# A change to a kernel

A Trainium2 kernel in raw Bass. Each change is traced through the code before it is run; then its result is given, and at the end why.

## The inputs

The reference program's inputs, by name, type and shape:

~~~text
L0_attn_x: float32 [2, 512, 256]
L0_attn_Wq: float32 [256, 256]
L0_attn_bq: float32 [256]
L0_attn_Wk: float32 [256, 256]
L0_attn_bk: float32 [256]
L0_attn_Wv: float32 [256, 256]
L0_attn_bv: float32 [256]
L0_ffn_gate_w: float32 [64, 256]
L0_ffn_w_gate_up: float32 [64, 352, 256]
L0_ffn_w_down: float32 [64, 256, 176]
L0_ffn_ws_gate_up: float32 [704, 256]
L0_ffn_ws_down: float32 [256, 352]
~~~

## The kernel

This version passes the check below. Parts that the changes do not touch are left out, as marked.

~~~python
from contextlib import ExitStack
import concourse.bass as bass
from concourse import mybir
P = 128
T, H = 1024, 256
NC = T // P
E, TOPK, F = 64, 6, 176
FS = 352
HEADS, D = 8, 32
HG = P // D
NG = H // P
SEQ_CHUNKS = 4
ROW = H + E
EXTRA = 2
TILES = E + EXTRA
RING = 16
TILE_BITS = 7
F1 = P
F2 = F - F1
W1C = 2 * 2 * F + H
ACC_ROWS = T + P
BIG = 3.0e38
UNCHOSEN = 4096.0
SKIP = 4096
C32 = {}
_at = 0
for _n, _w in (("ident", P), ("mask8", 8), ("padrow", 1), ("iota_e", E), ("iota_s", P), ("hmask", HG),
               ("gc", NG), ("bdmask", P), ("kscale", H), ("qscale", NG * P), ("decay", HEADS * P)):
    C32[_n] = (_at, _at + _w)
    _at += _w
C32W = _at
C32_LATE = C32["hmask"][0]
LATE = 4
AHEAD = 8
FIRST_LOADS = 12
WARM_UP = 14
PACE = 3
LOOP_PACE = 2
C16 = {}
_at = 0
for _n, _w in (("tri", P), ("ones", P), ("place", 240), ("tok", NC * E), ("tokc", NC)):
# ... lines 42 to 44 left out
def build(nc, x, wq, wkv, bq, bkv, gate, sgu, sdn, w1, w2, c32, c16, out):
    f32, f16, i32 = mybir.dt.float32, mybir.dt.float16, mybir.dt.int32
    ALU = mybir.AluOpType
    ACT = mybir.ActivationFunctionType
    AX = mybir.AxisListType.X
    table = nc.dram_tensor("table", [T, ROW], f32, kind="Internal").ap()
    acc = [nc.dram_tensor(f"acc{k}", [ACC_ROWS, H], f32, kind="Internal").ap() for k in range(2)]
    with ExitStack() as ctx:
        def sb(name, shape, dt=f32):
            return ctx.enter_context(nc.sbuf_tensor(name, shape, dt))
        def sem(name):
            return ctx.enter_context(nc.semaphore(name))
        k32 = sb("k32", [P, C32W])
        k16 = sb("k16", [P, C16W], f16)
        def c_32(n):
            return k32[:, C32[n][0]:C32[n][1]]
        def c_16(n):
            return k16[:, C16[n][0]:C16[n][1]]
        ident = c_32("ident")
        def slab(name, words):
            return sb(name, [P, words])
        def view(s, at, *dims, dt=f32):
            n = 1
            for d in dims:
                n *= d
            v = s[:, at:at + n * mybir.dt.size(dt) // 4]
            if dt != f32:
                v = v.bitcast(dt)
            names = "abcd"[:len(dims)]
            return v.rearrange(f"p ({' '.join(names)}) -> p {' '.join(names)}", **dict(zip(names, dims)))
# ... lines 75 to 79 left out
        qT = view(x_slab, 0, NG, T)
# ... lines 81 to 90 left out
        LG = NC * (E + 2)
        NE = NC * E
# ... lines 93 to 96 left out
        exm = view(route, 2 * LG + NE, NC, E)
        rank_i = sb("rank_i", [P, NE], i32)
        digits = slab("digits", AHEAD * ROW)
        qT_lo = view(digits, 0, NG, T)
        lo_i = view(digits, 0, NE, dt=i32)
        hi_i = view(digits, NE, NE, dt=i32)
        lo_h = view(digits, 2 * NE, NE, dt=f16)
# ... lines 104 to 106 left out
        state = view(route, 0, 2, NG, P)
# ... lines 108 to 134 left out
        with nc.sbuf_tensor("w1_ring", [P, RING * W1C], f32) as ring:
            w1_sb = view(ring, 0, RING, W1C)
        with nc.sbuf_tensor("first_slots", [P, FIRST_LOADS * W1C], f32), \
                nc.sbuf_tensor("xn_hi", [P, NG, T], f32) as xn_hi, nc.sbuf_tensor("xn_lo0", [P, T], f32) as xn_lo0:
            pass
        qsT = sb("qsT", [P, NG, T])
        kT_hi, kT_lo = sb("kT_hi", [P, NG, T]), sb("kT_lo", [P, NG, T])
        sact_hi, sact_lo = sb("sact_hi", [P, 3, T]), sb("sact_lo", [P, 3, T])
        qbd_hi, qbd_lo = sb("qbd_hi", [P, 2, HG, P]), sb("qbd_lo", [P, 2, HG, P])
        sdn_hi = sb("sdn_hi", [P, 3, H])
        slab("end_of_ring", RING * W1C - 3 * NG * T - 6 * T - 4 * HG * P - 3 * H)
        q_round = kT_lo
        with nc.sbuf_tensor("first_w2_slots", [P, FIRST_LOADS * H], f32), \
                nc.sbuf_tensor("wkv_lo", [P, NG, 2 * H], f32) as wkv_lo:
            pass
        w2_slab = slab("w2_slab", RING * H)
        w2_sb = view(w2_slab, 0, RING, H)[0:F2]
        ks = view(w2_slab, 0, NC, H)
        stmp = view(w2_slab, NC * H, 2, 512)
        pT = view(w2_slab, NC * H + 1024, 2, HG * P)
        gcol = sb("gcol", [P, AHEAD], i32)
        scol = sb("scol", [P, 8], i32)
        rows = view(digits, 0, AHEAD, ROW)
# ... lines 158 to 160 left out
        sdn_lo = xT_both[:, 0:3, :]
# ... lines 162 to 164 left out
        with nc.sbuf_tensor("xn_lo1", [P, T], f32) as xn_lo1:
# ... lines 166 to 168 left out
        kv = sb("kv", [P, NC, 2 * H])
        with nc.sbuf_tensor("one_hots", [P, 24 * NE // 2], f32) as hots:
            lo_hot = view(hots, 0, NC * 8, 16, 8, dt=f16)
            hi_hot = view(hots, 16 * NE // 2, 8, NC, E, dt=f16)
        with nc.sbuf_tensor("routed_sums", [P, 2 * NC * H], f32) as sums:
# ... lines 174 to 176 left out
        w_lo = view(w_split, 4 * 4 * F, 2, 4 * F)
        sgu_sb = sb("sgu_sb", [P, NG, 2 * FS])
        res = sb("res", [P, 2, H])
        ps = [ctx.enter_context(nc.psum_tensor(f"ps{b}", [P, 512], f32)) for b in range(8)]
        x_in = [sem(f"x_in{n}") for n in range(4)]
        ident_in = sem("ident_in")
        c16_in = sem("c16_in")
# ... lines 184 to 220 left out
        late_in = sem("late_in")
        acc_in, x_again_in = sem("acc_in"), sem("x_again_in")
        sgu_ps, stmp_sb = sem("sgu_ps"), sem("stmp_sb")
        kvb_ready, qs_ready, ks_ready = sem("kvb_ready"), sem("qs_ready"), sem("ks_ready")
        prod_sb, shi_sb, slo_sb = sem("prod_sb"), sem("shi_sb"), sem("slo_sb")
        q_rounded, q_low, sdn_hi_ready, sdn_lo_ready = (
            sem("q_rounded"), sem("q_low"), sem("sdn_hi_ready"), sem("sdn_lo_ready"))
        qhi_sb, qlo_sb = sem("qhi_sb"), sem("qlo_sb")
        kT_ps, kT_a, kT_v = sem("kT_ps"), sem("kT_a"), sem("kT_v")
        s_ps, p_sb = sem("s_ps"), sem("p_sb")
        o_ps, st_ps, st_sb = sem("o_ps"), sem("st_ps"), sem("st_sb")
        xab_ready, res_sb = sem("xab_ready"), sem("res_sb")
# ... lines 233 to 237 left out
        acc_v = [a.rearrange("(c p) h -> p c h", p=P) for a in acc]
        def rr(ap):
            return ap.bitcast(mybir.dt.float32r)
        def bc(ap, shape):
            return ap.unsqueeze(2).to_broadcast(shape)
        ov_steps = sem("ov_steps")
        LO_POOL = 3
        LISTED = (8, 12)
        def fetched_at(k):
            if k < RING - AHEAD:
                return k
            return k - LATE if RING - AHEAD <= k - LATE < RING + EXTRA - AHEAD else None
# ... lines 250 to 262 left out
            def load_expert(slot, e):
                sp.dma_start(w1_sb[:, slot, :], w1[e, :, :]).then_inc(w_in[slot], 16)
                sp.dma_start(w2_sb[:, slot, :], w2[e, :, :]).then_inc(w_in[slot], 16)
# ... lines 266 to 322 left out
        def _(pool):
# ... lines 324 to 332 left out
            G = nc.gpsimd
# ... lines 334 to 355 left out
            def gather(r):
                pool.indirect_dma_start(
                    out=rows[:, r, :], out_offset=None, in_=table,
                    in_offset=bass.IndirectOffsetOnAxis(ap=gcol[:, r:r + 1], axis=0),
                    bounds_check=T - 1, oob_is_err=False).then_inc(rows_in[r], 16)
            def scatter(k):
                pool.indirect_dma_start(
                    out=acc[k % 2], out_offset=bass.IndirectOffsetOnAxis(ap=scol[:, k % 8:k % 8 + 1], axis=0),
                    in_=y[:, k % 4, :], in_offset=None, compute_op=ALU.add).then_inc(acc_done[k % 2], 16)
# ... lines 365 to 367 left out
            def fetch(t, k):
                pool.wait_ge(gcol_ready, t + 2)
                pool.sem_inc(pool_waited, 1)
                gather(k % AHEAD)
            def store(t, k):
                pool.wait_ge(y_sb, t + 1)
                pool.wait_ge(scol_ready, t + 1)
                pool.wait_ge(acc_done[k % 2], (t - k) * 8 + 16 * (k // 2 + 1))
                pool.sem_inc(pool_waited, 1)
                scatter(k)
# ... lines 378 to 388 left out
            with pool.If(n_ov > 0):
                with pool.Fori(0, n_ov) as j:
                    pool.wait_ge(ov_idx_ready, j + 1)
                    pool.sem_inc(pool_waited, 1)
                    pool.indirect_dma_start(
                        out=rows[:, 0, :], out_offset=None, in_=table,
                        in_offset=bass.IndirectOffsetOnAxis(ap=ov_idx[:, 0:1], axis=0),
                        bounds_check=T - 1, oob_is_err=False).then_inc(ov_rows_in, 16)
                    pool.wait_ge(y_sb, j + (TILES + 1))
                    pool.wait_ge(acc_done[0], j * 16 + 16 * (TILES // 2 + 1))
# ... lines 399 to 401 left out
                        in_=y[:, 0, :], in_offset=None, compute_op=ALU.add).then_inc(acc_done[0], 16)
            pool.wait_ge(y_ps, n_ov + TILES)
            pool.sem_inc(pool_waited, 1)
            pool.wait_ge(q_rounded, 1)
            for g in range(NG):
                ins = G.tensor_tensor(qT_lo[:, g, :], qT[:, g, :], q_round[:, g, :], ALU.subtract)
                ins.then_inc(q_low, 1)
            pool.wait_ge(sdn_hi_ready, 2)
            G.tensor_tensor(rr(sdn_lo[:, 0:2, :]), sdn_sb[:, 0:2, :], sdn_hi[:, 0:2, :], ALU.subtract)\
                .then_inc(sdn_lo_ready, 1)
            last = FS - 2 * P
            G.tensor_tensor(rr(sdn_lo[0:last, 2, :]), sdn_sb[0:last, 2, :], sdn_hi[0:last, 2, :], ALU.subtract)\
                .then_inc(sdn_lo_ready, 1)
            pool.wait_ge(late_in, 32)
            pool.wait_ge(q_low, NG)
            def q_low_heads(u):
                c, g = u // 2, u % 2
                if u >= 2:
                    pool.wait_ge(s_ps, u - 1)
                G.tensor_tensor(rr(qbd_lo[:, u % 2, :, :]),
                                qT_lo[:, g, c * P:(c + 1) * P].unsqueeze(1).to_broadcast([P, HG, P]),
                                bc(c_32("hmask"), [P, HG, P]), ALU.mult).then_inc(qlo_sb, 1)
            def low_product(n):
                rows_n = P if n % 3 < 2 else last
                cols = slice((n // 3) * 512, (n // 3 + 1) * 512)
                pool.wait_ge(shi_sb, n + 1)
                G.tensor_tensor(rr(sact_lo[0:rows_n, n % 3, cols]), sprod[0:rows_n, n % 2, :],
                                sact_hi[0:rows_n, n % 3, cols], ALU.subtract).then_inc(slo_sb, 1)
            for n in range(5):
                low_product(n)
                if n in (1, 2):
                    q_low_heads(n - 1)
            for c in range(NC):
                if c < NC - 1:
                    q_low_heads(2 * c + 2)
                    q_low_heads(2 * c + 3)
                if c == 0:
                    low_product(5)
                    pool.wait_ge(acc_in, 32)
                    pool.wait_ge(x_again_in, 32)
                G.tensor_tensor(acc_sb[1][:, c, :], acc_sb[1][:, c, :], acc_sb[0][:, c, :], ALU.add)\
                    .then_inc(pool_step, 1)
                pool.wait_ge(pool_step, c + 1)
# ... lines 445 to 447 left out
        def _(act_e):
            act_e.wait_ge(var_ready, 1)
            nc.scalar.activation(rs[:, 1, :], rs[:, 0, :], ACT.Sqrt).then_inc(std_ready, 1)
            for n in range(2):
                act_e.wait_ge(xnT_ps, n + 1)
                nc.scalar.copy(xnT[:, 0, n * 512:(n + 1) * 512], ps[n][:]).then_inc(xnT_a, 1)
            for k, ready in enumerate((xnT_a, xnT_v)):
                act_e.wait_ge(ready, 2)
                nc.scalar.copy(rr(xn_hi[:, k, :]), xnT[:, k, :]).then_inc(xhi_ready, 1)
            act_e.wait_ge(wkv_in, 16)
            nc.scalar.copy(rr(wkv_hi), wkv_sb[:]).then_inc(wkv_hi_ready, 1)
            act_e.wait_ge(shifted_ready, 1)
            for c in range(NC):
# ... lines 461 to 474 left out
            def split_w(i, k):
                t = i * RING + k
                act_e.wait_ge(w_in[k % RING], i * 32 + 32 * (k // RING + 1))
                if not (isinstance(t, int) and t < 4):
                    act_e.wait_ge(gu_ps, t - 3)
                nc.scalar.copy(rr(w_hi[:, k % 4, :]), w1_sb[:, k % RING, 0:4 * F]).then_inc(whi_sb, 1)
            def evac_xT(t, k):
                act_e.wait_ge(xT_ps, t + 1)
                if not (isinstance(t, int) and t < 2):
                    act_e.wait_ge(gu_ps, t - 1)
                nc.scalar.copy(rr(xT[:, k % 2, :]), ps[k % 2][:, 0:H]).then_inc(xT_sb, 1)
            def silu(t, k):
                act_e.wait_ge(gu_ps, t + 1)
                if not (isinstance(t, int) and t < 2):
                    act_e.wait_ge(act_sb, t - 1)
                nc.scalar.activation(sg[:, k % 2, :], ps[2 + k % 2][:, 0:F], ACT.Silu).then_inc(sg_sb, 1)
            def evac_aT(t, k):
                act_e.wait_ge(aT_ps, t + 1)
                if not (isinstance(t, int) and t < 2):
                    act_e.wait_ge(y_ps, t - 1)
                nc.scalar.copy(aT[:, k % 2, :], ps[4 + k % 2][:, 0:2 * P]).then_inc(aT_sb, 1)
            def evac_y(t, k, first):
                act_e.wait_ge(y_ps, t + 1)
                if not first:
                    act_e.wait_ge(acc_done[k % 2], (t - k) * 8 + 16 * (k // 2))
                nc.scalar.copy(y[:, k % 4, :], ps[6 + k % 2][:, 0:H]).then_inc(y_sb, 1)
# ... lines 501 to 511 left out
            def expert_act(i, k, ahead=3):
                t = i * RING + k
                if not (isinstance(t, int) and t < 2):
                    evac_y(t - 2, k - 2, isinstance(t, int) and t < 6)
                if ahead >= 3:
                    split_w(i, k + 3)
                if ahead >= 1:
                    silu(t + 1, k + 1)
                if ahead >= 2:
                    evac_xT(t + 2, k)
                evac_aT(t, k)
# ... lines 523 to 533 left out
            with act_e.If(n_ov > 0):
                with act_e.Fori(0, n_ov) as j:
                    act_e.wait_ge(ov_w_in, j * 32 + 32)
                    nc.scalar.copy(rr(w_hi[:, 0, :]), w1_sb[:, 0, 0:4 * F]).then_inc(whi_sb, 1)
                    act_e.wait_ge(xT_ps, j + (TILES + 1))
                    nc.scalar.copy(rr(xT[:, 0, :]), ps[0][:, 0:H]).then_inc(xT_sb, 1)
                    act_e.wait_ge(gu_ps, j + (TILES + 1))
                    nc.scalar.activation(sg[:, 0, :], ps[2][:, 0:F], ACT.Silu).then_inc(sg_sb, 1)
                    act_e.wait_ge(aT_ps, j + (TILES + 1))
                    nc.scalar.copy(aT[:, 0, :], ps[4][:, 0:2 * P]).then_inc(aT_sb, 1)
                    act_e.wait_ge(y_ps, j + (TILES + 1))
                    act_e.wait_ge(acc_done[0], j * 16 + 16 * (TILES // 2 + 1))
                    nc.scalar.copy(y[:, 0, :], ps[6][:, 0:H]).then_inc(y_sb, 1)
            act_e.wait_ge(y_ps, n_ov + TILES)
            nc.scalar.copy(rr(q_round[:]), qT[:]).then_inc(q_rounded, 1)
            act_e.wait_ge(shared_in, 64)
            last = FS - 2 * P
            nc.scalar.copy(rr(sdn_hi[:, 0:2, :]), sdn_sb[:, 0:2, :]).then_inc(sdn_hi_ready, 1)
            nc.scalar.copy(rr(sdn_hi[0:last, 2, :]), sdn_sb[0:last, 2, :]).then_inc(sdn_hi_ready, 1)
            def high_product(n):
                rows_n = P if n % 3 < 2 else last
                act_e.wait_ge(prod_sb, n + 1)
                nc.scalar.copy(rr(sact_hi[0:rows_n, n % 3, (n // 3) * 512:(n // 3 + 1) * 512]),
                               sprod[0:rows_n, n % 2, :]).then_inc(shi_sb, 1)
            def q_high_heads(u):
                c, g = u // 2, u % 2
                if u >= 2:
                    act_e.wait_ge(s_ps, u - 1)
                for h in range(HG):
                    ins = nc.scalar.activation(rr(qbd_hi[:, u % 2, h, :]), qT[:, g, c * P:(c + 1) * P], ACT.Identity,
                                               scale=c_32("hmask")[:, h:h + 1])
                ins.then_inc(qhi_sb, 1)
            act_e.wait_ge(late_in, 32)
            for n in range(6):
                act_e.wait_ge(sgu_ps, n + 1)
                if n >= 2:
                    act_e.wait_ge(prod_sb, n - 1)
                rows_n = P if n % 3 < 2 else last
                nc.scalar.activation(stmp[0:rows_n, n % 2, :], ps[(n % 2) * 2][0:rows_n, :], ACT.Silu)\
                    .then_inc(stmp_sb, 1)
                if n >= 1:
                    high_product(n - 1)
                if n in (1, 2):
                    q_high_heads(n - 1)
                if n in (3, 4):
                    half = n - 3
                    act_e.wait_ge(kT_ps, half + 1)
                    for g in range(NG):
                        nc.scalar.copy(rr(kT_hi[:, g, half * 512:(half + 1) * 512]), ps[4 + 2 * g + half][:])\
                            .then_inc(kT_a, 1)
            for u in range(2, 2 * NC):
                q_high_heads(u)
                if u == 2:
                    high_product(5)
        @block.vector
        def _(dve):
            step = [0]
            def link(ins):
                step[0] += 1
                ins.then_inc(dve_step, 1)
                dve.wait_ge(dve_step, step[0])
            V = nc.vector
# ... lines 596 to 609 left out
            for c in range(NC):
                V.tensor_scalar(tab[:, c, 0:H], x_sb[:, c, :], mv[:, c, 0:1], rs[:, 2, c:c + 1],
                                ALU.subtract, ALU.mult).then_inc(xn_ready, 1)
            V.memset(lg[:, :, E:E + 2], BIG)
            V.memset(ov_ones[:], 1.0)
# ... lines 615 to 659 left out
            def indices(lst, tmp, g_out, s_out):
                V.tensor_scalar(tmp[0], lst, 0.0, float(SKIP + 1), ALU.is_equal, ALU.mult)
                link(V.tensor_scalar(tmp[1], lst, 0.0, c_32("padrow"), ALU.is_equal, ALU.mult))
                V.scalar_tensor_tensor(g_out, lst, -1.0, tmp[0], ALU.add, ALU.add)
                return V.scalar_tensor_tensor(s_out, lst, -1.0, tmp[1], ALU.add, ALU.add)
# ... lines 665 to 675 left out
            def gate_up(t, k, comb):
                dve.wait_ge(sg_sb, t + 1)
                if not (isinstance(t, int) and t < 2):
                    dve.wait_ge(aT_ps, t - 1)
                V.scalar_tensor_tensor(act[:, k % 2, 0:F], ps[2 + k % 2][:, F:2 * F], comb, sg[:, k % 2, :],
                                       ALU.mult, ALU.mult).then_inc(act_sb, 1)
            def w_low(t, k):
                dve.wait_ge(whi_sb, t + 1)
                if not (isinstance(t, int) and t < 2):
                    dve.wait_ge(gu_ps, t - 1)
                V.tensor_tensor(rr(w_lo[:, k % 2, :]), w1_sb[:, k % RING, 0:4 * F], w_hi[:, k % 4, :],
                                ALU.subtract).then_inc(wlo_sb, 1)
            def x_low(t, k):
                dve.wait_ge(xT_sb, t + 1)
                V.tensor_tensor(rr(xT_lo[:, k % 2, :]), ps[k % 2][:, 0:H], xT[:, k % 2, :], ALU.subtract)\
                    .then_inc(xlo_sb, 1)
            def extra_expert(n, chained):
                chained(V.tensor_scalar(ov_one[:, n, :], ov[:, 1, :], ov_j[:], None, ALU.is_gt))
                chained(V.scalar_tensor_tensor(ov_one[:, n, :], ov[:, 2, :], ov_j[:], ov_one[:, n, :],
                                               ALU.is_le, ALU.mult))
                chained(V.tensor_tensor(ov[:, 3, :], ov_one[:, n, :], c_32("iota_e"), ALU.mult))
                chained(V.tensor_reduce(ov_s[:, 0:1], ov[:, 3, :], AX, ALU.add))
                V.tensor_copy(ov_e[:, n:n + 1], ov_s[0:1, 0:1]).then_inc(ov_expert_ready, 1)
            def extra_base(n, chained):
                chained(V.tensor_tensor(ov[:, 3, :], ov_one[:, n, :], ov[:, 2, :], ALU.mult))
                chained(V.tensor_reduce(ov_s[:, 1:2], ov[:, 3, :], AX, ALU.add))
                chained(V.scalar_tensor_tensor(ov_first[:, n:n + 1], ov_s[:, 1:2], float(-P), ov_base[:],
                                               ALU.mult, ALU.add))
                V.tensor_scalar(ov_j[:], ov_j[:], 1.0, None, ALU.add)
                chained(V.tensor_scalar(ov_base[:], ov_base[:], float(P), None, ALU.add))
            def extra_select(n, chained):
                chained(V.tensor_tensor(ov_sel[:], rank_f[:].rearrange("p (c e) -> p c e", e=E),
                                        ov_one[:, n, :].unsqueeze(1).to_broadcast([P, NC, E]), ALU.mult))
            def extra_place(n, chained):
                chained(V.tensor_reduce(ov_rank[:], ov_sel[:], AX, ALU.add))
                chained(V.tensor_scalar(ov_adj[:], ov_rank[:], ov_first[:, n:n + 1], None, ALU.subtract))
            def hot_half(n):
                part, shape = slice(n * (NC // 2), (n + 1) * (NC // 2)), [P, NC // 2, P]
                return V.tensor_tensor(ov_hot[:, part, :], c_32("iota_s").unsqueeze(1).to_broadcast(shape),
                                       bc(ov_adj[:, part], shape), ALU.is_equal)
            def extra_hot(n, chained):
                hot_half(0)
            def extra_hot_rest(n, chained):
                hot_half(1).then_inc(ov_hot_ready, 1)
            def extra_weight(r, n, chained):
                chained(V.tensor_tensor(ov_comb[:], rows[:, r, H:ROW], ov_one[:, n, :], ALU.mult))
                chained(V.tensor_reduce(ov_s[:, 4:5], ov_comb[:], AX, ALU.add))
            def extra_indices(n, bank):
                dve.wait_ge(ov_list_ps, n + 1)
                lst = bank[:, H:H + 1]
                link(indices(lst, (ov_t[:, 0:1], ov_t[:, 1:2]), gidx[:, E + n:E + n + 1], sidx[:, E + n:E + n + 1]))
# ... lines 727 to 775 left out
                def olink(ins):
                    count[0] += 1
                    ins.then_inc(ov_steps, 1)
                    dve.wait_ge(ov_steps, j * OV_LINKS + count[0])
# ... lines 780 to 784 left out
                olink(V.tensor_scalar(ov_t[:, 1:2], lst, 0.0, c_32("padrow"), ALU.is_equal, ALU.mult))
# ... lines 786 to 797 left out
            OV_LINKS = 14
            with dve.If(n_ov > 0):
                with dve.Fori(0, n_ov) as j:
                    ov_body(j)
            dve.wait_ge(late_in, 32)
            def bias_kv(c):
                V.tensor_tensor(kv[:, c, :], kv[:, c, :], bkv_sb[:], ALU.add).then_inc(kvb_ready, 1)
            dve.wait_ge(kv_sb, NC)
            dve.wait_ge(q_sb, 4)
# ... lines 807 to 810 left out
            for n in range(6):
# ... lines 812 to 816 left out
                if n >= 2:
                    dve.wait_ge(slo_sb, n - 1)
                V.tensor_tensor(sprod[0:rows_n, n % 2, :], ps[(n % 2) * 2 + 1][0:rows_n, :], stmp[0:rows_n, n % 2, :],
                                ALU.mult).then_inc(prod_sb, 1)
                if n < 2:
                    for f in extra[4 + 2 * n:6 + 2 * n]:
                        f()
                    if n == 1:
                        dve.wait_ge(kvb_ready, NC)
                        for c in range(NC):
                            V.tensor_tensor(ks[:, c, :], kv[:, c, 0:H], c_32("kscale"), ALU.mult).then_inc(ks_ready, 1)
                elif n in (3, 4):
                    dve.wait_ge(q_low, NG)
                    half = n - 3
                    for g in range(NG):
                        dve.wait_ge(kT_a, NG * half + g + 1)
                        part = slice(half * 512, (half + 1) * 512)
                        V.tensor_tensor(rr(kT_lo[:, g, part]), ps[4 + 2 * g + half][:], kT_hi[:, g, part],
                                        ALU.subtract).then_inc(kT_v, 1)
                elif n == 2:
                    for g in range(NG):
                        V.tensor_tensor(qsT[:, g, :].rearrange("p (c i) -> p c i", i=P),
                                        qT[:, g, :].rearrange("p (c i) -> p c i", i=P),
                                        c_32("qscale")[:, g * P:(g + 1) * P].unsqueeze(1).to_broadcast([P, NC, P]),
                                        ALU.mult).then_inc(qs_ready, 1)
            n_state = 0
            for u in range(2 * NC):
                c, g = u // 2, u % 2
                dve.wait_ge(s_ps, u + 1)
                if u >= 2:
                    dve.wait_ge(o_ps, u - 1)
                V.tensor_tensor(pT[:, u % 2, :], ps[u % 2][:],
                                c_32("decay")[:, g * HG * P:(g + 1) * HG * P], ALU.mult).then_inc(p_sb, 1)
                if u >= 2 and u % 2 == 0:
                    finish = c - 1
                    dve.wait_ge(xab_ready, finish + 1)
                    dve.wait_ge(o_ps, 2 * (finish + 1))
                    if finish >= 2:
                        dve.wait_ge(out_done[finish % 2], 16 * (finish // 2))
                    V.tensor_tensor(res[:, finish % 2, :], ps[4 + finish % 2][:, 0:H], acc_sb[1][:, finish, :],
                                    ALU.add).then_inc(res_sb, 1)
                if c % SEQ_CHUNKS < SEQ_CHUNKS - 1:
                    m = c % SEQ_CHUNKS
                    n_state += 1
                    dve.wait_ge(st_ps, n_state)
                    if m == 0:
                        V.tensor_tensor(state[:, 0, g, :], ps[6 + n_state % 2][:, 0:P], c_32("bdmask"), ALU.mult)\
                            .then_inc(st_sb, 1)
                    else:
                        dve.wait_ge(st_sb, n_state - 1)
                        link(V.tensor_tensor(st_t[:], ps[6 + n_state % 2][:, 0:P], c_32("bdmask"), ALU.mult))
                        V.scalar_tensor_tensor(state[:, m % 2, g, :], state[:, (m - 1) % 2, g, :],
                                               c_32("gc")[:, g:g + 1], st_t[:], ALU.mult, ALU.add).then_inc(st_sb, 1)
            dve.wait_ge(xab_ready, NC)
            dve.wait_ge(o_ps, 2 * NC)
            dve.wait_ge(out_done[(NC - 1) % 2], 16 * ((NC - 1) // 2))
            V.tensor_tensor(res[:, (NC - 1) % 2, :], ps[4 + (NC - 1) % 2][:, 0:H], acc_sb[1][:, NC - 1, :],
                            ALU.add).then_inc(res_sb, 1)
        @block.tensor
        def _(pe):
# ... lines 877 to 897 left out
            def q_unit(m):
                g, n = m // 2, m % 2
                if m >= 2:
                    pe.wait_ge(q_sb, m - 1)
                for k in range(NG):
                    ins = mm(ps[m % 2][:], wq_sb[:, k, g * P:(g + 1) * P], xnT[:, k, n * 512:(n + 1) * 512],
                             start=(k == 0), stop=(k == NG - 1))
                ins.then_inc(q_ps, 1)
# ... lines 906 to 922 left out
            def kv_chunk(c):
                if c >= 4:
                    pe.wait_ge(kv_sb, c - 3)
                part = slice(c * P, (c + 1) * P)
                for k in range(NG):
                    passes = ((xn_hi[:, k, part], wkv_hi), (xn_lo[k][:, part], wkv_hi), (xn_hi[:, k, part], wkv_lo))
                    for n, (a, b) in enumerate(passes):
                        ins = mm(ps[c % 4][:], rr(a), rr(b[:, k, :]), start=(k == 0 and n == 0),
                                 stop=(k == NG - 1 and n == 2))
                ins.then_inc(kv_ps, 1)
# ... lines 933 to 948 left out
            def trans_x(t, k, rows_sem, rows_val, r):
                pe.wait_ge(rows_sem, rows_val)
                if not (isinstance(t, int) and t < 2):
                    pe.wait_ge(xlo_sb, t - 1)
                for h in range(NG):
                    ins = nc.tensor.transpose(ps[k % 2][:, h * P:(h + 1) * P], rows[:, r, h * P:(h + 1) * P], ident)
                ins.then_inc(xT_ps, 1)
# ... lines 956 to 969 left out
            def trans_act(t, k):
                pe.wait_ge(act_sb, t + 1)
                if not (isinstance(t, int) and t < 2):
                    pe.wait_ge(aT_sb, t - 1)
                for h in range(2):
                    ins = nc.tensor.transpose(ps[4 + k % 2][:, h * P:(h + 1) * P],
                                              act[:, k % 2, h * P:(h + 1) * P], ident)
                ins.then_inc(aT_ps, 1)
            def token_list(bank):
                for c in range(NC):
                    ins = mm(bank[:, H:H + 1], ov_hot[:, c, :], k16[:, C16["tokc"][0] + c:C16["tokc"][0] + c + 1],
                             start=(c == 0), stop=(c == NC - 1))
                ins.then_inc(ov_list_ps, 1)
            def down(t, k, slot, listed=None):
                if not (isinstance(t, int) and t < 2):
                    pe.wait_ge(y_sb, t - 1)
                if listed is not None:
                    pe.wait_ge(ov_hot_ready, listed + 1)
                    token_list(ps[6 + k % 2])
                pe.wait_ge(aT_sb, t + 1)
                mm(ps[6 + k % 2][:, 0:H], aT[:, k % 2, 0:P], w1_sb[:, slot, 4 * F:W1C], start=True, stop=False)
                mm(ps[6 + k % 2][:, 0:H], aT[0:F2, k % 2, P:2 * P], w2_sb[0:F2, slot, :],
                   start=False, stop=True).then_inc(y_ps, 1)
# ... lines 993 to 997 left out
            def expert_pe(i, k, ahead=2, first=False, listed=None):
                t = i * RING + k
                if ahead >= 1:
                    k1 = k + 1
                    gate_up(t + 1, k1, k1 % RING, w_in[k1 % RING], i * 32 + 32 * (k1 // RING + 1))
                if ahead >= 2:
                    k2 = k + 2
                    trans_x(t + 2, k2, rows_in[k2 % AHEAD], i * (16 * (RING // AHEAD)) + 16 * (k2 // AHEAD + 1),
                            k2 % AHEAD)
                trans_act(t, k)
                if not first:
                    down(t - 1, k - 1, (k - 1) % RING, listed)
# ... lines 1010 to 1030 left out
            for m in range(6):
                n, f = m // 3, m % 3
                fw = P if f < 2 else FS - 2 * P
                if m in (3, 4):
# ... lines 1035 to 1038 left out
                    for c in range(4 * half, 4 * half + 4):
                        for g in range(NG):
                            ins = nc.tensor.transpose(ps[4 + 2 * g + half][:, (c % 4) * P:(c % 4 + 1) * P],
                                                      kv[:, c, g * P:(g + 1) * P], ident)
                    ins.then_inc(kT_ps, 1)
                if m >= 2:
                    pe.wait_ge(prod_sb, m - 1)
                else:
                    pe.wait_ge(y_sb, TILES)
                for o in range(2):
                    for k in range(NG):
                        ins = mm(ps[(m % 2) * 2 + o][0:fw, :], sgu_sb[:, k, o * FS + f * P:o * FS + f * P + fw],
                                 xnT[:, k, n * 512:(n + 1) * 512], start=(k == 0), stop=(k == NG - 1))
                ins.then_inc(sgu_ps, 1)
            def scores(u):
                c, g = u // 2, u % 2
                if u >= 2:
                    pe.wait_ge(p_sb, u - 1)
                else:
                    pe.wait_ge(prod_sb, 5)
                pe.wait_ge(qhi_sb, u + 1)
                pe.wait_ge(qlo_sb, u + 1)
                passes = ((kT_hi, qbd_hi), (kT_lo, qbd_hi), (kT_hi, qbd_lo))
                for n, (a, b) in enumerate(passes):
                    ins = mm(ps[u % 2][:], rr(a[:, g, c * P:(c + 1) * P]),
                             rr(b[:, u % 2, :, :].rearrange("p h i -> p (h i)")), start=(n == 0), stop=(n == 2))
                ins.then_inc(s_ps, 1)
            pe.wait_ge(kT_a, 2 * NG)
            pe.wait_ge(kT_v, 2 * NG)
            pe.wait_ge(qs_ready, NG)
            pe.wait_ge(ks_ready, NC)
            scores(0)
            n_state = 0
            for u in range(2 * NC):
                c, g, m = u // 2, u % 2, (u // 2) % SEQ_CHUNKS
                bank = ps[4 + c % 2]
                if u + 1 < 2 * NC:
                    scores(u + 1)
                if m < SEQ_CHUNKS - 1:
                    n_state += 1
                    if n_state >= 3:
                        pe.wait_ge(st_sb, n_state - 2)
                    mm(ps[6 + n_state % 2][:, 0:P], ks[:, c, g * P:(g + 1) * P], kv[:, c, H + g * P:H + (g + 1) * P],
                       start=True, stop=True).then_inc(st_ps, 1)
                if g == 0:
                    if c == 0:
                        pe.wait_ge(sdn_lo_ready, 2)
                    if c % 4 == 0:
                        pe.wait_ge(slo_sb, 3 if c < 4 else 6)
                    if c >= 2:
                        pe.wait_ge(res_sb, c - 1)
                    for f in range(3):
                        fw = P if f < 2 else FS - 2 * P
                        for n, (a, b) in enumerate(((sact_hi, sdn_hi), (sact_lo, sdn_hi), (sact_hi, sdn_lo))):
                            mm(bank[:, 0:H], rr(a[0:fw, f, c * P:(c + 1) * P]), rr(b[0:fw, f, :]),
                               start=(f == 0 and n == 0), stop=False)
                if m > 0:
                    pe.wait_ge(st_sb, (c // SEQ_CHUNKS) * 2 * (SEQ_CHUNKS - 1) + 2 * (m - 1) + g + 1)
                    mm(bank[:, g * P:(g + 1) * P], qsT[:, g, c * P:(c + 1) * P], state[:, (m - 1) % 2, g, :],
                       start=False, stop=False)
                pe.wait_ge(p_sb, u + 1)
                for h in range(HG):
                    at = g * P + h * D
                    ins = mm(bank[:, at:at + D], pT[:, u % 2, h * P:(h + 1) * P], kv[:, c, H + at:H + at + D],
                             start=False, stop=(h == HG - 1 and g == 1))
                ins.then_inc(o_ps, 1)
def _constants():
    import numpy as np
    p = np.arange(P)
    betas = np.linspace(np.log2(1.0 / 32.0), np.log2(1.0 / 512.0), HEADS).astype(np.float32)
    g = (np.float32(1.0) - np.exp2(betas).astype(np.float32)).astype(np.float64)
    a = {}
    a["ident"] = np.eye(P)
    a["mask8"] = (p[:, None] % 8 == np.arange(8)[None, :])
    a["padrow"] = (T + 1 + p)[:, None]
    a["iota_e"] = np.tile(np.arange(E), (P, 1))
    a["iota_s"] = np.tile(np.arange(P), (P, 1))
    a["hmask"] = (p[:, None] // D == np.arange(HG)[None, :])
    head = np.arange(NG)[None, :] * HG + p[:, None] // D
    a["gc"] = g[head] ** P
    a["bdmask"] = (p[:, None] // D == p[None, :] // D)
    a["kscale"] = g[np.arange(H)[None, :] // D] ** (P - 1 - p)[:, None]
    a["qscale"] = (g[head][:, :, None] ** (p + 1)[None, None, :]).reshape(P, NG * P)
    diff = p[None, None, :] - p[:, None, None]
    a["decay"] = np.where(diff >= 0, g[None, :, None] ** np.maximum(diff, 0), 0.0).reshape(P, HEADS * P)
    c32 = np.concatenate([np.asarray(a[n], np.float32) for n in C32], 1)
    b = {}
    b["tri"] = (p[:, None] < p[None, :])
    b["ones"] = np.ones((P, P))
    b["place"] = (np.arange(240)[None, :] - 112 == p[:, None] // 8)
    tok = np.arange(NC)[None, :] * P + p[:, None] + 1
    b["tok"] = np.repeat(tok, E, axis=1)
    b["tokc"] = tok
    c16 = np.concatenate([np.asarray(b[n], np.float16) for n in C16], 1)
    return c32, c16
def kernel(**inputs):
# ... lines 1135 to 1138 left out
    def halves(w):
        return np.ascontiguousarray(w.reshape(NG, P, -1).transpose(1, 0, 2))
# ... lines 1141 to 1158 left out
    args = [nc.dram_tensor(f"in_{n}", a.shape, mybir.dt.from_np(a.dtype), kind="ExternalInput").ap()
            for n, a in arrays.items()]
    out = nc.dram_tensor("out", (T, H), mybir.dt.float32, kind="ExternalOutput").ap()
# ... lines 1162 to 1165 left out
~~~

## The check

Each version is built for the chip and then run in the instruction-level simulator with its race detector on. The run must end, and the outputs must be finite and agree with the reference within bounds. A version can fail by a data race, a semaphore race, a deadlock, NaN or inf, wrong values, a read of memory that it has not written, or a refusal by the build. The simulator fills memory that was never written with NaN and refuses most reads of bytes that still belong to an earlier tile.

## Change 1, to the kernel above

~~~diff
--- before.py
+++ after.py
@@ -24,12 +24,11 @@
 SKIP = 4096
 C32 = {}
 _at = 0
-for _n, _w in (("ident", P), ("mask8", 8), ("padrow", 1), ("iota_e", E), ("iota_s", P), ("hmask", HG),
-               ("gc", NG), ("bdmask", P), ("kscale", H), ("qscale", NG * P), ("decay", HEADS * P)):
+for _n, _w in (("ident", P), ("mask8", 8), ("padrow", 1), ("iota_e", E), ("iota_s", P), ("gc", NG), ("bdmask", P), ("kscale", H), ("qscale", NG * P), ("decay", HEADS * P)):
     C32[_n] = (_at, _at + _w)
     _at += _w
 C32W = _at
-C32_LATE = C32["hmask"][0]
+C32_LATE = C32["gc"][0]
 LATE = 4
 AHEAD = 8
 FIRST_LOADS = 12
@@ -97,7 +96,6 @@
         exm = view(route, 2 * LG + NE, NC, E)
         rank_i = sb("rank_i", [P, NE], i32)
         digits = slab("digits", AHEAD * ROW)
-        qT_lo = view(digits, 0, NG, T)
         lo_i = view(digits, 0, NE, dt=i32)
         hi_i = view(digits, NE, NE, dt=i32)
         lo_h = view(digits, 2 * NE, NE, dt=f16)
@@ -138,12 +136,11 @@
                 nc.sbuf_tensor("xn_hi", [P, NG, T], f32) as xn_hi, nc.sbuf_tensor("xn_lo0", [P, T], f32) as xn_lo0:
             pass
         qsT = sb("qsT", [P, NG, T])
-        kT_hi, kT_lo = sb("kT_hi", [P, NG, T]), sb("kT_lo", [P, NG, T])
+        kT = sb("kT", [P, NG, T])
         sact_hi, sact_lo = sb("sact_hi", [P, 3, T]), sb("sact_lo", [P, 3, T])
-        qbd_hi, qbd_lo = sb("qbd_hi", [P, 2, HG, P]), sb("qbd_lo", [P, 2, HG, P])
         sdn_hi = sb("sdn_hi", [P, 3, H])
-        slab("end_of_ring", RING * W1C - 3 * NG * T - 6 * T - 4 * HG * P - 3 * H)
-        q_round = kT_lo
+        pT = sb("pT", [P, 4, HG * P])
+        slab("end_of_ring", RING * W1C - 2 * NG * T - 6 * T - 3 * H - 4 * HG * P)
         with nc.sbuf_tensor("first_w2_slots", [P, FIRST_LOADS * H], f32), \
                 nc.sbuf_tensor("wkv_lo", [P, NG, 2 * H], f32) as wkv_lo:
             pass
@@ -151,7 +148,6 @@
         w2_sb = view(w2_slab, 0, RING, H)[0:F2]
         ks = view(w2_slab, 0, NC, H)
         stmp = view(w2_slab, NC * H, 2, 512)
-        pT = view(w2_slab, NC * H + 1024, 2, HG * P)
         gcol = sb("gcol", [P, AHEAD], i32)
         scol = sb("scol", [P, 8], i32)
         rows = view(digits, 0, AHEAD, ROW)
@@ -177,7 +173,8 @@
         w_lo = view(w_split, 4 * 4 * F, 2, 4 * F)
         sgu_sb = sb("sgu_sb", [P, NG, 2 * FS])
         res = sb("res", [P, 2, H])
-        ps = [ctx.enter_context(nc.psum_tensor(f"ps{b}", [P, 512], f32)) for b in range(8)]
+        banks = ctx.enter_context(nc.psum_tensor("ps", [P, 8, 512], f32))
+        ps = [banks[:, b, :] for b in range(8)]
         x_in = [sem(f"x_in{n}") for n in range(4)]
         ident_in = sem("ident_in")
         c16_in = sem("c16_in")
@@ -223,9 +220,7 @@
         sgu_ps, stmp_sb = sem("sgu_ps"), sem("stmp_sb")
         kvb_ready, qs_ready, ks_ready = sem("kvb_ready"), sem("qs_ready"), sem("ks_ready")
         prod_sb, shi_sb, slo_sb = sem("prod_sb"), sem("shi_sb"), sem("slo_sb")
-        q_rounded, q_low, sdn_hi_ready, sdn_lo_ready = (
-            sem("q_rounded"), sem("q_low"), sem("sdn_hi_ready"), sem("sdn_lo_ready"))
-        qhi_sb, qlo_sb = sem("qhi_sb"), sem("qlo_sb")
+        sdn_hi_ready, sdn_lo_ready = sem("sdn_hi_ready"), sem("sdn_lo_ready")
         kT_ps, kT_a, kT_v = sem("kT_ps"), sem("kT_a"), sem("kT_v")
         s_ps, p_sb = sem("s_ps"), sem("p_sb")
         o_ps, st_ps, st_sb = sem("o_ps"), sem("st_ps"), sem("st_sb")
@@ -402,43 +397,23 @@
                         in_=y[:, 0, :], in_offset=None, compute_op=ALU.add).then_inc(acc_done[0], 16)
             pool.wait_ge(y_ps, n_ov + TILES)
             pool.sem_inc(pool_waited, 1)
-            pool.wait_ge(q_rounded, 1)
-            for g in range(NG):
-                ins = G.tensor_tensor(qT_lo[:, g, :], qT[:, g, :], q_round[:, g, :], ALU.subtract)
-                ins.then_inc(q_low, 1)
             pool.wait_ge(sdn_hi_ready, 2)
             G.tensor_tensor(rr(sdn_lo[:, 0:2, :]), sdn_sb[:, 0:2, :], sdn_hi[:, 0:2, :], ALU.subtract)\
                 .then_inc(sdn_lo_ready, 1)
             last = FS - 2 * P
             G.tensor_tensor(rr(sdn_lo[0:last, 2, :]), sdn_sb[0:last, 2, :], sdn_hi[0:last, 2, :], ALU.subtract)\
                 .then_inc(sdn_lo_ready, 1)
-            pool.wait_ge(late_in, 32)
-            pool.wait_ge(q_low, NG)
-            def q_low_heads(u):
-                c, g = u // 2, u % 2
-                if u >= 2:
-                    pool.wait_ge(s_ps, u - 1)
-                G.tensor_tensor(rr(qbd_lo[:, u % 2, :, :]),
-                                qT_lo[:, g, c * P:(c + 1) * P].unsqueeze(1).to_broadcast([P, HG, P]),
-                                bc(c_32("hmask"), [P, HG, P]), ALU.mult).then_inc(qlo_sb, 1)
             def low_product(n):
                 rows_n = P if n % 3 < 2 else last
                 cols = slice((n // 3) * 512, (n // 3 + 1) * 512)
                 pool.wait_ge(shi_sb, n + 1)
                 G.tensor_tensor(rr(sact_lo[0:rows_n, n % 3, cols]), sprod[0:rows_n, n % 2, :],
                                 sact_hi[0:rows_n, n % 3, cols], ALU.subtract).then_inc(slo_sb, 1)
-            for n in range(5):
+            for n in range(6):
                 low_product(n)
-                if n in (1, 2):
-                    q_low_heads(n - 1)
-            for c in range(NC):
-                if c < NC - 1:
-                    q_low_heads(2 * c + 2)
-                    q_low_heads(2 * c + 3)
-                if c == 0:
-                    low_product(5)
-                    pool.wait_ge(acc_in, 32)
-                    pool.wait_ge(x_again_in, 32)
+            pool.wait_ge(acc_in, 32)
+            pool.wait_ge(x_again_in, 32)
+            for c in range(NC):
                 G.tensor_tensor(acc_sb[1][:, c, :], acc_sb[1][:, c, :], acc_sb[0][:, c, :], ALU.add)\
                     .then_inc(pool_step, 1)
                 pool.wait_ge(pool_step, c + 1)
@@ -545,7 +520,6 @@
                     act_e.wait_ge(acc_done[0], j * 16 + 16 * (TILES // 2 + 1))
                     nc.scalar.copy(y[:, 0, :], ps[6][:, 0:H]).then_inc(y_sb, 1)
             act_e.wait_ge(y_ps, n_ov + TILES)
-            nc.scalar.copy(rr(q_round[:]), qT[:]).then_inc(q_rounded, 1)
             act_e.wait_ge(shared_in, 64)
             last = FS - 2 * P
             nc.scalar.copy(rr(sdn_hi[:, 0:2, :]), sdn_sb[:, 0:2, :]).then_inc(sdn_hi_ready, 1)
@@ -555,15 +529,6 @@
                 act_e.wait_ge(prod_sb, n + 1)
                 nc.scalar.copy(rr(sact_hi[0:rows_n, n % 3, (n // 3) * 512:(n // 3 + 1) * 512]),
                                sprod[0:rows_n, n % 2, :]).then_inc(shi_sb, 1)
-            def q_high_heads(u):
-                c, g = u // 2, u % 2
-                if u >= 2:
-                    act_e.wait_ge(s_ps, u - 1)
-                for h in range(HG):
-                    ins = nc.scalar.activation(rr(qbd_hi[:, u % 2, h, :]), qT[:, g, c * P:(c + 1) * P], ACT.Identity,
-                                               scale=c_32("hmask")[:, h:h + 1])
-                ins.then_inc(qhi_sb, 1)
-            act_e.wait_ge(late_in, 32)
             for n in range(6):
                 act_e.wait_ge(sgu_ps, n + 1)
                 if n >= 2:
@@ -573,18 +538,11 @@
                     .then_inc(stmp_sb, 1)
                 if n >= 1:
                     high_product(n - 1)
-                if n in (1, 2):
-                    q_high_heads(n - 1)
                 if n in (3, 4):
                     half = n - 3
                     act_e.wait_ge(kT_ps, half + 1)
-                    for g in range(NG):
-                        nc.scalar.copy(rr(kT_hi[:, g, half * 512:(half + 1) * 512]), ps[4 + 2 * g + half][:])\
-                            .then_inc(kT_a, 1)
-            for u in range(2, 2 * NC):
-                q_high_heads(u)
-                if u == 2:
-                    high_product(5)
+                    nc.scalar.copy(kT[:, 0, half * 512:(half + 1) * 512], ps[4 + half][:]).then_inc(kT_a, 1)
+            high_product(5)
         @block.vector
         def _(dve):
             step = [0]
@@ -826,13 +784,9 @@
                         for c in range(NC):
                             V.tensor_tensor(ks[:, c, :], kv[:, c, 0:H], c_32("kscale"), ALU.mult).then_inc(ks_ready, 1)
                 elif n in (3, 4):
-                    dve.wait_ge(q_low, NG)
                     half = n - 3
-                    for g in range(NG):
-                        dve.wait_ge(kT_a, NG * half + g + 1)
-                        part = slice(half * 512, (half + 1) * 512)
-                        V.tensor_tensor(rr(kT_lo[:, g, part]), ps[4 + 2 * g + half][:], kT_hi[:, g, part],
-                                        ALU.subtract).then_inc(kT_v, 1)
+                    dve.wait_ge(kT_ps, half + 1)
+                    V.tensor_copy(kT[:, 1, half * 512:(half + 1) * 512], ps[6 + half][:]).then_inc(kT_v, 1)
                 elif n == 2:
                     for g in range(NG):
                         V.tensor_tensor(qsT[:, g, :].rearrange("p (c i) -> p c i", i=P),
@@ -840,14 +794,17 @@
                                         c_32("qscale")[:, g * P:(g + 1) * P].unsqueeze(1).to_broadcast([P, NC, P]),
                                         ALU.mult).then_inc(qs_ready, 1)
             n_state = 0
-            for u in range(2 * NC):
-                c, g = u // 2, u % 2
-                dve.wait_ge(s_ps, u + 1)
-                if u >= 2:
-                    dve.wait_ge(o_ps, u - 1)
-                V.tensor_tensor(pT[:, u % 2, :], ps[u % 2][:],
-                                c_32("decay")[:, g * HG * P:(g + 1) * HG * P], ALU.mult).then_inc(p_sb, 1)
-                if u >= 2 and u % 2 == 0:
+            for c in range(NC):
+                dve.wait_ge(s_ps, c + 1)
+                for g in range(NG):
+                    u = 2 * c + g
+                    if u >= 4:
+                        dve.wait_ge(o_ps, u - 3)
+                    V.tensor_tensor(pT[:, u % 4, :].rearrange("p (h i) -> p h i", i=P),
+                                    banks[:, 0:HG, g * P:(g + 1) * P],
+                                    c_32("decay")[:, g * HG * P:(g + 1) * HG * P].rearrange("p (h i) -> p h i", i=P),
+                                    ALU.mult).then_inc(p_sb, 1)
+                if c >= 1:
                     finish = c - 1
                     dve.wait_ge(xab_ready, finish + 1)
                     dve.wait_ge(o_ps, 2 * (finish + 1))
@@ -855,8 +812,10 @@
                         dve.wait_ge(out_done[finish % 2], 16 * (finish // 2))
                     V.tensor_tensor(res[:, finish % 2, :], ps[4 + finish % 2][:, 0:H], acc_sb[1][:, finish, :],
                                     ALU.add).then_inc(res_sb, 1)
-                if c % SEQ_CHUNKS < SEQ_CHUNKS - 1:
-                    m = c % SEQ_CHUNKS
+                m = c % SEQ_CHUNKS
+                if m == SEQ_CHUNKS - 1:
+                    continue
+                for g in range(NG):
                     n_state += 1
                     dve.wait_ge(st_ps, n_state)
                     if m == 0:
@@ -1050,58 +1009,58 @@
                         ins = mm(ps[(m % 2) * 2 + o][0:fw, :], sgu_sb[:, k, o * FS + f * P:o * FS + f * P + fw],
                                  xnT[:, k, n * 512:(n + 1) * 512], start=(k == 0), stop=(k == NG - 1))
                 ins.then_inc(sgu_ps, 1)
-            def scores(u):
-                c, g = u // 2, u % 2
-                if u >= 2:
-                    pe.wait_ge(p_sb, u - 1)
-                else:
-                    pe.wait_ge(prod_sb, 5)
-                pe.wait_ge(qhi_sb, u + 1)
-                pe.wait_ge(qlo_sb, u + 1)
-                passes = ((kT_hi, qbd_hi), (kT_lo, qbd_hi), (kT_hi, qbd_lo))
-                for n, (a, b) in enumerate(passes):
-                    ins = mm(ps[u % 2][:], rr(a[:, g, c * P:(c + 1) * P]),
-                             rr(b[:, u % 2, :, :].rearrange("p h i -> p (h i)")), start=(n == 0), stop=(n == 2))
+            def scores(c):
+                if c >= 1:
+                    pe.wait_ge(p_sb, 2 * c)
+                for g in range(NG):
+                    at = g * P
+                    for h in range(HG):
+                        rows_h = slice(h * D, (h + 1) * D)
+                        ins = mm(ps[h][:, at:at + P], kT[rows_h, g, c * P:(c + 1) * P],
+                                 qT[rows_h, g, c * P:(c + 1) * P], start=True, stop=True)
                 ins.then_inc(s_ps, 1)
-            pe.wait_ge(kT_a, 2 * NG)
-            pe.wait_ge(kT_v, 2 * NG)
+            pe.wait_ge(kT_a, 2)
+            pe.wait_ge(kT_v, 2)
             pe.wait_ge(qs_ready, NG)
             pe.wait_ge(ks_ready, NC)
+            pe.wait_ge(prod_sb, 6)
             scores(0)
             n_state = 0
-            for u in range(2 * NC):
-                c, g, m = u // 2, u % 2, (u // 2) % SEQ_CHUNKS
+            for c in range(NC):
+                m = c % SEQ_CHUNKS
                 bank = ps[4 + c % 2]
-                if u + 1 < 2 * NC:
-                    scores(u + 1)
+                if c == 0:
+                    pe.wait_ge(sdn_lo_ready, 2)
+                if c % 4 == 0:
+                    pe.wait_ge(slo_sb, 3 if c < 4 else 6)
+                if c >= 2:
+                    pe.wait_ge(res_sb, c - 1)
+                for f in range(3):
+                    fw = P if f < 2 else FS - 2 * P
+                    for n, (a, b) in enumerate(((sact_hi, sdn_hi), (sact_lo, sdn_hi), (sact_hi, sdn_lo))):
+                        mm(bank[:, 0:H], rr(a[0:fw, f, c * P:(c + 1) * P]), rr(b[0:fw, f, :]),
+                           start=(f == 0 and n == 0), stop=False)
+                if c + 1 < NC:
+                    scores(c + 1)
                 if m < SEQ_CHUNKS - 1:
-                    n_state += 1
-                    if n_state >= 3:
-                        pe.wait_ge(st_sb, n_state - 2)
-                    mm(ps[6 + n_state % 2][:, 0:P], ks[:, c, g * P:(g + 1) * P], kv[:, c, H + g * P:H + (g + 1) * P],
-                       start=True, stop=True).then_inc(st_ps, 1)
-                if g == 0:
-                    if c == 0:
-                        pe.wait_ge(sdn_lo_ready, 2)
-                    if c % 4 == 0:
-                        pe.wait_ge(slo_sb, 3 if c < 4 else 6)
-                    if c >= 2:
-                        pe.wait_ge(res_sb, c - 1)
-                    for f in range(3):
-                        fw = P if f < 2 else FS - 2 * P
-                        for n, (a, b) in enumerate(((sact_hi, sdn_hi), (sact_lo, sdn_hi), (sact_hi, sdn_lo))):
-                            mm(bank[:, 0:H], rr(a[0:fw, f, c * P:(c + 1) * P]), rr(b[0:fw, f, :]),
-                               start=(f == 0 and n == 0), stop=False)
-                if m > 0:
-                    pe.wait_ge(st_sb, (c // SEQ_CHUNKS) * 2 * (SEQ_CHUNKS - 1) + 2 * (m - 1) + g + 1)
-                    mm(bank[:, g * P:(g + 1) * P], qsT[:, g, c * P:(c + 1) * P], state[:, (m - 1) % 2, g, :],
-                       start=False, stop=False)
-                pe.wait_ge(p_sb, u + 1)
-                for h in range(HG):
-                    at = g * P + h * D
-                    ins = mm(bank[:, at:at + D], pT[:, u % 2, h * P:(h + 1) * P], kv[:, c, H + at:H + at + D],
-                             start=False, stop=(h == HG - 1 and g == 1))
-                ins.then_inc(o_ps, 1)
+                    for g in range(NG):
+                        n_state += 1
+                        if n_state >= 3:
+                            pe.wait_ge(st_sb, n_state - 2)
+                        mm(ps[6 + n_state % 2][:, 0:P], ks[:, c, g * P:(g + 1) * P],
+                           kv[:, c, H + g * P:H + (g + 1) * P], start=True, stop=True).then_inc(st_ps, 1)
+                for g in range(NG):
+                    u = 2 * c + g
+                    if m > 0:
+                        pe.wait_ge(st_sb, (c // SEQ_CHUNKS) * 2 * (SEQ_CHUNKS - 1) + 2 * (m - 1) + g + 1)
+                        mm(bank[:, g * P:(g + 1) * P], qsT[:, g, c * P:(c + 1) * P], state[:, (m - 1) % 2, g, :],
+                           start=False, stop=False)
+                    pe.wait_ge(p_sb, u + 1)
+                    for h in range(HG):
+                        at = g * P + h * D
+                        ins = mm(bank[:, at:at + D], pT[:, u % 4, h * P:(h + 1) * P], kv[:, c, H + at:H + at + D],
+                                 start=False, stop=(h == HG - 1 and g == 1))
+                    ins.then_inc(o_ps, 1)
 def _constants():
     import numpy as np
     p = np.arange(P)
@@ -1113,7 +1072,6 @@
     a["padrow"] = (T + 1 + p)[:, None]
     a["iota_e"] = np.tile(np.arange(E), (P, 1))
     a["iota_s"] = np.tile(np.arange(P), (P, 1))
-    a["hmask"] = (p[:, None] // D == np.arange(HG)[None, :])
     head = np.arange(NG)[None, :] * HG + p[:, None] // D
     a["gc"] = g[head] ** P
     a["bdmask"] = (p[:, None] // D == p[None, :] // D)
~~~

### Trace

**Step 1. Hunks, in order.**
- `C32` loses `hmask`; `C32_LATE` becomes the start of `gc`.
- `qT_lo` (in `digits`) is removed.
- Ring area: `kT_hi`, `kT_lo`, `qbd_*` and `q_round` go; `kT` and a four-slot `pT` arrive; `end_of_ring` is re-sized.
- `pT` leaves `w2_slab`.
- PSUM becomes one tensor `banks`, with `ps[b]` an AP on it.
- Semaphores `q_rounded`, `q_low`, `qhi_sb`, `qlo_sb` are removed.
- Pool: the q split and `q_low_heads` go, as do the waits on `q_rounded`, `late_in`, `q_low` and `s_ps`. Six `low_product` calls now run first.
- ACT: `q_round`, `q_high_heads` and the `late_in` wait go; it copies only banks 4 and 5 into `kT[:, 0]`.
- DVE: copies banks 6 and 7 into `kT[:, 1]`; the chunk loop reads four banks at once.
- PE: `scores(c)` makes eight 32-row matmuls; the loop is per chunk.
- `_constants` drops `hmask`.

**Step 2. Does the ring area keep its size?** W1C = 2·2·176 + 256 = 960, so the ring is 15360 words. The old parts: 6144 + 6144 + 2048 + 768 = 15104, remainder 256. The new parts: qsT 2048, kT 2048, sact 6144, sdn_hi 768, pT 2048 = 13056, remainder 15360 − 4096 − 6144 − 768 − 2048 = 2304. The total is 15360 again, so every later address stands.

**Step 3. Is the ring dead when the new tensors are written?** `kT` and `pT` lie where w1 slots were. The writers are ACT at n=3, after `sgu_ps` 4, and DVE after `kT_ps`. PE reaches those signals only after its last `down`, and ACT also waits `y_ps` for `n_ov + TILES`. The last w1 readers, `w_low` and `split_w`, feed `gu_ps`, which precedes `y_ps`. `kT_lo` used to need `q_low` because `q_round` shared its bytes; with `q_round` gone that reader is gone too.

**Step 4. Constants.** `hmask` had readers only in the removed head functions. `gc`, `bdmask`, `kscale`, `qscale` and `decay` are read by DVE, which keeps `dve.wait_ge(late_in, 32)`. ACT and Pool read no late constant in the printed remainder. The early part ends where `iota_s` ends, and the host table is built from `C32` in order.

**Step 5. Pool's order.** `sdn_lo` is still written behind `y_ps` and `sdn_hi_ready` 2. `low_product(n)` waits `shi_sb` n+1. ACT calls `high_product(n-1)` at n = 1..5 and `high_product(5)` after; each waits `prod_sb` n+1. DVE's product at n=5 waits `slo_sb` 4, met by `low_product(3)`, whose `shi_sb` 4 comes from ACT's n=4. There is no circle. The `acc_in` and `x_again_in` waits stand before the first add. Lines 445 to 447 are not printed.

**Step 6. The kT evacuation.** PE transposes half 0 into banks 4 and 6, half 1 into 5 and 7, one `kT_ps` per half. ACT reads `ps[4 + half]`, DVE reads `ps[6 + half]`: different banks, so no collision. Counts: `kT_a` reaches 2 and `kT_v` reaches 2, exactly the new waits. Each transpose for half 1 writes banks nobody is reading. The first chunk matmul in bank 4 comes after both waits.

**Step 7. Are the 32-row matmuls legal, and do their banks collide?** `kT[rows_h, g, ...]` and `qT[rows_h, g, ...]` both start at partition 32h, with 32 rows. The Trainium skill's TensorE page says the row tile comes from the operands' start partition, at 0/32/64/96. Output is `ps[h][:, at:at + P]`, 128 partitions by 128 fp32, inside one bank. The PSUM page warns that different row tiles must not write one bank at the same time. Here row tile h always writes bank h, for g=0 and g=1 alike, so no two row tiles meet in a bank. The earlier full-height writers of banks 0 to 3 are the shared-expert matmuls, and `pe.wait_ge(prod_sb, 6)` shows them finished and read. The helper `mm` is not printed.

**Step 8. Does the second `start=True` in a bank hurt?** The g=1 matmul clears the bits of the whole bank, but g=0 is a complete single-matmul result and data stays. No one accumulates onto it. The open group in `bank` (4 or 5) is in another bank.

**Step 9. Meaning.** Output [key j, query i] for head h, group g is the sum over that head's 32 dims, the value that the block-diagonal form produced. DVE reads `banks[:, 0:HG, g*P:(g+1)*P]` as [P, 4, 128] and pairs it with `decay` at g·512 + h·128 + i. The shapes of output, PSUM input and SBUF input agree. There is one PSUM input, and the advanced-details page allows reading several banks in one instruction. `pT[:, u % 4, h*P:...]` matches.

**Step 10. PE and DVE on banks 0 to 3.** `scores(c+1)` waits `p_sb` 2c+2, both products of chunk c, so DVE has left all four banks. DVE waits `s_ps` c+1, attached to the last matmul; matmuls complete in program order. Could the read overlap the write? Both directions are waited.

**Step 11. Deadlock by hand.** c=0: PE scores(0), sdn matmuls, scores(1) waits `p_sb` 2; DVE gives it after `s_ps` 1, no `o_ps` needed. Then st 1, 2; DVE serves `st_ps` 1, 2. PE outputs need `p_sb` 1, 2; `o_ps` = 2. c=1: DVE needs `s_ps` 2 (issued), products u=2,3, then `o_ps` 2. PE's scores(2) wants `p_sb` 4: available. st n=3 wants `st_sb` 1, n=4 wants 2: done. c=4: PE wants `res_sb` 3, given in DVE's iteration 3 behind `o_ps` 6. DVE iteration 4, u=8 wants `o_ps` 5, u=9 wants 6, both from PE chunk 2. PE n_state=7 wants `st_sb` 5. c=7: no scores, m=3, no states; `st_sb` wanted 6+4+g+1 = 11, 12, the total of 12. All are met.

**Step 12. Reuse of pT and state.** Slot u%4 is rewritten after `o_ps` u−3, so u−4 was read. At c=4, `state[:, 0]` is rewritten after `o_ps` 8, and chunk 3 was its last reader. At c=2 it is rewritten after `o_ps` 4, behind chunk 1's read. `st_t` is guarded by `st_sb` n−1.

**Step 13. Names and PSUM form.** `ps[b]` is now an AP; `ps[b][:]`, `ps[b][:, 0:H]` and `ps[b][0:fw, :]` index it like the handle. 8·512·4 bytes = 16 KiB, all of PSUM. No printed line uses a removed name. Uses in unprinted lines cannot be seen.

**Step 14. Weighing.** No printed line yields a fault. The riskiest new access is DVE's four-bank read against the next `scores`, closed by `pe.wait_ge(p_sb, 2 * c)`, with the row tile at partition 96 second, closed by one bank per `h`. What stays open is the builder's treatment of 32-row operands through `mm`. The forecast is a pass.

Verdict before the run: it passes the check (chance of passing: 83 in 100).

### Result

The version passed the check. It also gave the right result on a Trainium2 chip.

## Why change 1 passed

A near version failed with a data race:

~~~text
PsumBankConflict: PSUM bank conflict (core 0): DVE READ(ps) and the earlier PE WRITE(ps) both use PSUM bank 0, partitions 0-31, and nothing orders them: the earlier instruction is PE instruction #1051 and engine DVE is only synchronized with PE instructions through #1042.
Prior Instruction I-4213 :  PE Matmult out=[dt.float32@ps_set+384:[[4096, 128], [1, 128]]] in=[dt.float32@x_slab_set+1152:[[2048, 32], [1, 128]], dt.float32@kT_set+1152:[[2048, 32], [1, 128]]] start_tensor_calc=True stop_tensor_calc=True tile_size=(32, 128) tile_position=(0, 0) 
[cut]
~~~

From that version to this one (the hunks that bear on the fault; 4 others are left out):

~~~diff
--- before.py
+++ after.py
@@ -795,14 +795,15 @@
                                         ALU.mult).then_inc(qs_ready, 1)
             n_state = 0
-            for u in range(2 * NC):
-                c, g = u // 2, u % 2
-                dve.wait_ge(s_ps, u + 1)
-                if u >= 2:
-                    dve.wait_ge(o_ps, u - 1)
-                at = (u % 4) * P
-                V.tensor_tensor(pT[:, u % 2, :].rearrange("p (h i) -> p h i", i=P), banks[:, 0:HG, at:at + P],
-                                c_32("decay")[:, g * HG * P:(g + 1) * HG * P].rearrange("p (h i) -> p h i", i=P),
-                                ALU.mult).then_inc(p_sb, 1)
-                if u >= 2 and u % 2 == 0:
+            for c in range(NC):
+                dve.wait_ge(s_ps, c + 1)
+                for g in range(NG):
+                    u = 2 * c + g
+                    if u >= 4:
+                        dve.wait_ge(o_ps, u - 3)
+                    V.tensor_tensor(pT[:, u % 4, :].rearrange("p (h i) -> p h i", i=P),
+                                    banks[:, 0:HG, g * P:(g + 1) * P],
+                                    c_32("decay")[:, g * HG * P:(g + 1) * HG * P].rearrange("p (h i) -> p h i", i=P),
+                                    ALU.mult).then_inc(p_sb, 1)
+                if c >= 1:
                     finish = c - 1
                     dve.wait_ge(xab_ready, finish + 1)
@@ -1008,13 +1011,13 @@
                 ins.then_inc(sgu_ps, 1)
             def scores(c):
-                if c >= 2:
-                    pe.wait_ge(p_sb, 2 * c - 2)
+                if c >= 1:
+                    pe.wait_ge(p_sb, 2 * c)
                 for g in range(NG):
-                    at = ((2 * c + g) % 4) * P
+                    at = g * P
                     for h in range(HG):
                         rows_h = slice(h * D, (h + 1) * D)
                         ins = mm(ps[h][:, at:at + P], kT[rows_h, g, c * P:(c + 1) * P],
                                  qT[rows_h, g, c * P:(c + 1) * P], start=True, stop=True)
-                    ins.then_inc(s_ps, 1)
+                ins.then_inc(s_ps, 1)
             pe.wait_ge(kT_a, 2)
             pe.wait_ge(kT_v, 2)
~~~

The most fragile place is banks 0 to 3, where DVE's `banks[:, 0:HG, g * P:(g + 1) * P]` reads all four banks that PE's next `scores` writes.

The near version tried to share those banks by columns. Its `at = ((2 * c + g) % 4) * P` gave any four successive `u` separate columns, and `if c >= 2: pe.wait_ge(p_sb, 2 * c - 2)` put no wait before `scores(1)`. The message's PE instruction fits that call: `ps_set+384` is column 384, `kT_set+1152` is 1024 + 128 (g=1, c=1), and `tile_position=(0, 0)` is h=0. DVE was synchronized with PE only through #1042. The read is likely that of u=0, at columns 0 to 127; the message does not name it.

The deciding rule is in the Trainium skill's PSUM page, and the message applies it: two engines collide on a bank × quadrant even at disjoint columns.

In this version `if c >= 1: pe.wait_ge(p_sb, 2 * c)` holds `scores(c)` until both products of chunk c−1 are done. In the other direction `dve.wait_ge(s_ps, c + 1)` waits for the last of the eight matmuls, since the increment now stands after both loops. Separate columns for successive chunks are then unnecessary, and `at = g * P` is enough.

The trace in hindsight. Step 10 decided it, naming both waits that order PE and DVE on banks 0 to 3. One step is false. Step 3 says "The last w1 readers, `w_low` and `split_w`"; `down` reads `w1_sb[:, slot, 4 * F:W1C]` later, and its completion raises `y_ps`, so the wait on `y_ps` still covers the ring. The counts in steps 2, 5, 11 and 12 recount as written. The result settles the doubts left on unprinted lines: the helper `mm` in steps 7 and 14, removed names in step 13, and Pool's lines after the add in step 5.

To carry over. When a change lets one engine read several PSUM banks that another engine refills, check the waits in both directions per bank and quadrant; putting the two in different columns of a bank does not separate them.
